# A change to a kernel

A Trainium2 kernel in raw Bass. Each change is traced through the code before it is run; then its result is given, and at the end why.

## The inputs

From the reference program:

~~~python
kernel_name = 'mk_adj_resnorm_d2_adj_r2_de5e19'
_drawn_inputs = setup_inputs
def setup_inputs(seed: int=0):
    np.random.seed(seed)
    _w = jnp.asarray
    def _rec_inputs():
        import jax
        import jax.numpy as jnp
        _gk = jax.random.key(seed)
        x = -9.806e-05 + 1 * jax.random.normal(jax.random.fold_in(_gk, 1), (2048, 64), jnp.float32)
        _a = jax.random.bernoulli(jax.random.fold_in(_gk, 2), 0.000976562, (2048, 2048))
        _af = _a.astype(jnp.float32)
        adj = _af
        return (x, adj)
    x, adj = _rec_inputs()
    def _L0_gnn_setup():
        import jax, jax.numpy as jnp
        import numpy as np
        N, D_IN, D_OUT = (4096, 64, 64)
        MAX_NEIGH = 100
        DECAY = 0.5
        key = jax.random.key(seed)
        k1, k2, k3, k4 = jax.random.split(key, 4)
        stdv = 1.0 / np.sqrt(D_OUT)
        inputs = {'input': jax.random.normal(k1, (N, D_IN), dtype=jnp.float32), 'adj': jax.random.randint(k2, (N, N), 0, 2).astype(jnp.float32), 'weight': jax.random.uniform(k3, (D_IN, D_OUT), minval=-stdv, maxval=stdv, dtype=jnp.float32), 'bias': jax.random.uniform(k4, (D_OUT,), minval=-stdv, maxval=stdv, dtype=jnp.float32)}
        return inputs
    _L0_gnn_all = _L0_gnn_setup()
    _L0_gnn_in = {k: v for k, v in _L0_gnn_all.items() if k in ('weight', 'bias')}
    del _L0_gnn_all
    def _L1_gnn_setup():
        import jax, jax.numpy as jnp
        import numpy as np
        N, D_IN, D_OUT = (8192, 64, 64)
        AVG_DEG = 32.0
        L2_EPS = 1e-12
        key = jax.random.key(seed)
        kx, ka, kw, kb = jax.random.split(key, 4)
        X = jax.random.normal(kx, (N, D_IN), dtype=jnp.float32)
        adj = (jax.random.uniform(ka, (N, N)) < AVG_DEG / N).astype(jnp.float32)
        bound = 1.0 / np.sqrt(2 * D_IN)
        W = jax.random.uniform(kw, (2 * D_IN, D_OUT), dtype=jnp.float32, minval=-bound, maxval=bound)
        b = jax.random.uniform(kb, (D_OUT,), dtype=jnp.float32, minval=-bound, maxval=bound)
        return {'X': X, 'adj': adj, 'W': W, 'b': b}
    _L1_gnn_all = _L1_gnn_setup()
    _L1_gnn_in = {k: v for k, v in _L1_gnn_all.items() if k in ('W', 'b')}
    del _L1_gnn_all
    return {'x': x, 'adj': adj, 'L0_gnn_weight': _L0_gnn_in['weight'], 'L0_gnn_bias': _L0_gnn_in['bias'], 'L1_gnn_W': _L1_gnn_in['W'], 'L1_gnn_b': _L1_gnn_in['b']}
def setup_inputs(seed=0):
    import zlib
    import numpy as np
    out = dict(_drawn_inputs(seed))
    spreads = {}
    factors = {'L1_gnn_b': 3.942}
    for name, (base, spread) in spreads.items():
        noise = np.random.default_rng([zlib.crc32(name.encode()), seed]).standard_normal(out[name].shape)
        drawn = base * np.exp(spread * noise) if base else spread * noise
        out[name] = jnp.asarray(drawn.astype(out[name].dtype))
    for name, factor in factors.items():
        out[name] = (out[name] * factor).astype(out[name].dtype)
    return out
~~~

## The kernel

This version passes the check below. Parts that the changes do not touch are left out, as marked.

~~~python
from contextlib import ExitStack
import concourse.bass as bass
from concourse import mybir
P = 128
N, D = 2048, 64
NB = N // P
PARTS = 3
PD = PARTS * D
CH = 512
RT = CH // P
PAIRS = N // (2 * CH)
QB = 4
UNITS = 2 * NB // QB
RING = 8
WRING = 4
LAG = 3
PT = 2 * RT
SECOND = NB
FINISH = SECOND + LAG + 1
TS = 256
NEIGH = 100
EXP1 = 128
LN_EPS = 1e-5
SS_MIN = 1e-24
GENERAL_STEPS = (12, 20)
SUP_SCALE = 2.0 ** (127 - NEIGH)
LAYER1 = [(0, 0), (0, 1), (1, 0), (0, 2), (0, 3), (1, 1), (0, 4), (1, 2), (0, 5), (1, 3), (1, 4), (1, 5)]
LAST = 1
ALU = mybir.AluOpType
ACT = mybir.ActivationFunctionType
AX_X = mybir.AxisListType.X
F32 = mybir.dt.float32
BF16 = mybir.dt.bfloat16
I16 = mybir.dt.int16
I32 = mybir.dt.int32
def build(nc, x, adj, w0, b0, w1, b1, out):
    with ExitStack() as ctx:
        def sb(name, shape, dt):
            return ctx.enter_context(nc.sbuf_tensor(name, shape, dt))
        def psum(name, shape, dt):
            return ctx.enter_context(nc.psum_tensor(name, shape, dt))
        def sem(name):
            return ctx.enter_context(nc.semaphore(name))
# ... lines 44 to 46 left out
        xs = sb("xs", [P, NB, D], F32)
        xb = sb("xb", [P, NB, D], F32)
        xT = sb("xT", [P, NB // 2, P], F32)
        sup32 = sb("sup32", [P, NB, D], F32)
        left32 = sb("left32", [P, NB, D], F32)
        sup = sb("sup", [P, NB, PD], BF16)
        x1 = sb("x1", [P, NB, D], F32)
        x1T = sb("x1T", [P, PT // 2, P], F32)
        yu = sb("yu", [P, NB, 2, D], F32)
        ysp = sb("ysp", [P, NB, PD + 2], BF16)
# ... lines 57 to 60 left out
        wd0 = sb("wd0", [P, 2, D], F32)
        wd1 = sb("wd1", [P, 2, 2, D], F32)
        b0row = sb("b0row", [P, D], F32)
        b1row = sb("b1row", [P, D], F32)
        t0 = sb("t0", [P, 2 * PT, D], F32)
# ... lines 66 to 68 left out
        root = sb("root", [P, 2, 2 * PT], F32)
        small = sb("small", [P, 4, 2 * PT], F32)
        outs = sb("outs", [P, NB, D], F32)
# ... lines 72 to 75 left out
        weighted = sb("weighted", [P, 1], I32)
        def over_stage(k):
            return stage[:, k, :, :].rearrange("p r n -> p (r n)")
# ... lines 79 to 84 left out
        tmp = psum("tmp", [P, 2, CH], F32)
# ... lines 86 to 88 left out
        x_loaded = [sem(f"x_loaded{h}") for h in range(2)]
        w0_loaded = sem("w0_loaded")
        par_loaded = sem("par_loaded")
        adj_loaded = [sem(f"adj_loaded{i}") for i in range(RING)]
        wd_zeroed = sem("wd_zeroed")
        zeroed = sem("zeroed")
        ident32_ready = sem("ident32_ready")
        consts = sem("consts")
        xT_done = sem("xT_done")
        xT_ready = sem("xT_ready")
        sup_done = sem("sup_done")
        sup_steps = sem("sup_steps")
        sup_left = sem("sup_left")
        biased = sem("biased")
        scaled = sem("scaled")
        added = sem("added")
        squared = sem("squared")
        normed = sem("normed")
        summed = sem("summed")
        centred = sem("centred")
        spreads = sem("spreads")
        sup_ready = sem("sup_ready")
        tmp_full = sem("tmp_full")
        tmp_read = sem("tmp_read")
        cnt_done = [sem(f"cnt_done{i}") for i in range(2)]
        w_ready = [sem(f"w_ready{i}") for i in range(2)]
        w_used = [sem(f"w_used{i}") for i in range(2)]
        acc_read = sem("acc_read")
        x1_ready = sem("x1_ready")
        y_ready = sem("y_ready")
# ... lines 119 to 140 left out
        stored = sem("stored")
        groups = [(p, NB // 2 - 1 - k, c) for p in range(PAIRS) for k in range(NB // 2) for c in range(2)]
        fills = []
        for i, g in enumerate(groups):
            if i == FINISH + 5:
                fills += [("x1T", 0)]
            if i == FINISH + 6:
                fills += [("yu", 0, 0), ("yu", 0, 1)]
            fills.append(("adj", g))
        fills += [("x1T", 1), ("yu", 1, 0), ("yu", 1, 1)]
        fills += [("odd",)]
        number = {f: i for i, f in enumerate(fills)}
        def unit(p, bp, c):
            return p * UNITS + (NB // QB - 1 - bp // 2) * 2 + c
        def nth(p, b):
            return p * NB + NB - 1 - b
        x_v = x.rearrange("(t p) d -> p t d", p=P)
        out_v = out.rearrange("(t p) d -> p t d", p=P)
        adj_v = adj.rearrange("(c r p) (q n) -> c q p r n", r=RT, p=P, n=QB * P)
        block = ctx.enter_context(nc.Block())
        @block.sync
        def _(sp):
            for h in (1, 0):
                sp.dma_start(xs[:, h * PT:(h + 1) * PT, :], x_v[:, h * PT:(h + 1) * PT, :]).then_inc(x_loaded[h], 16)
            for p in range(PAIRS):
                for q in range(NB // QB):
                    for c in range(2):
                        u = p * UNITS + 2 * q + c
                        if u >= RING:
                            v = u - RING
                            old = (v // UNITS, 2 * (NB // QB - 1 - v % UNITS // 2), v % 2)
                            sp.wait_ge(tmp_full, number[("adj", old)] + 1)
                            sp.wait_ge(looked, groups.index(old) + 1)
                        sp.dma_start(stage[:, u % RING, :, :],
                                     adj_v[2 * p + c, NB // QB - 1 - q]).then_inc(adj_loaded[u % RING], 16)
            for g in range(2):
                sp.wait_ge(out_ready, g + 1)
                sp.dma_start(out_v[:, g * PT:(g + 1) * PT, :],
                             outs[:, g * PT:(g + 1) * PT, :]).then_inc(stored, 16)
            sp.wait_ge(stored, 32)
            sp.wait_ge(weighted_ready, 1)
            with sp.If(sp.value_load(weighted[0:1, 0:1]) > 0):
                sp.wait_ge(g_start, 1)
                for layer in range(2):
                    with sp.Fori(0, NB) as t:
                        n = t + layer * NB
                        sp.wait_ge(g_done, n + 1)
                        sp.dma_start(g_adj, adj[bass.ds(t * P, P), :]).then_inc(g_loaded, 16)
                        if layer == 1:
                            sp.wait_ge(g_done, n + 2)
                            sp.dma_start(out[bass.ds(t * P, P), :], outs[:, 0, :]).then_inc(g_stored, 16)
                sp.wait_ge(g_stored, 16 * (NB + 1))
        @block.gpsimd
        def _(pool):
            nc.gpsimd.memset(ident32[:], 0.0).then_inc(zeroed, 1)
            nc.gpsimd.memset(ident16[:], 0.0).then_inc(zeroed, 1)
            nc.gpsimd.memset(suffix[:], -float(EXP1)).then_inc(zeroed, 1)
            nc.gpsimd.memset(rest[:], -float(EXP1)).then_inc(zeroed, 1)
            def select(t, op, fill, s=1):
                return nc.gpsimd.affine_select(out=t[:, :], in_=t[:, :], compare_op=op, fill=fill, base=0,
                                               pattern=[[-s, P]], channel_multiplier=s)
            pool.wait_ge(zeroed, 4)
            select(ident32, ALU.not_equal, 1.0).then_inc(ident32_ready, 1)
            select(ident16, ALU.not_equal, 1.0).then_inc(consts, 1)
            pool.wait_ge(consts, 1)
            select(suffix, ALU.is_ge, 0.0).then_inc(consts, 1)
            select(rest, ALU.is_ge, 0.0, -1).then_inc(consts, 1)
            pool.wait_ge(consts, 3)
            select(suffix, ALU.not_equal, float(EXP1 * NEIGH)).then_inc(consts, 1)
            select(rest, ALU.not_equal, -float(EXP1 * (NEIGH + 1))).then_inc(consts, 1)
            nc.gpsimd.memset(ysp[:, :, PD:PD + 2], 1.0).then_inc(consts, 1)
            for p in range(PAIRS):
                for c in range(2):
                    pool.wait_ge(cnt_done[c], (p + 1) * NB)
                for b in range(p * PT, (p + 1) * PT):
                    d = adjT[:, b, b * P:(b + 1) * P]
                    nc.gpsimd.tensor_tensor(d, d, ident16[:, :], ALU.add).then_inc(diag_ready, 1)
                pool.wait_ge(tmp_read, number[("yu", p, 1)] + 1)
                u = yu[:, p * PT:(p + 1) * PT, 1, :]
                nc.gpsimd.tensor_tensor(u, u, b1row[:, :].unsqueeze(1).to_broadcast([P, PT, D]),
                                        ALU.add).then_inc(biased, 1)
            pool.wait_ge(biased, PAIRS)
            for g, step in LAYER1:
                v = slice(PT * g, PT * g + PT)
                if step == 0:
                    pool.wait_ge(scaled, g + 1)
                    nc.gpsimd.tensor_tensor(t0[:, v, :], t0[:, v, :], yu[:, v, 1, :], ALU.add).then_inc(added, 1)
                if step == 2 and g < LAST:
                    pool.wait_ge(normed, g + 1)
                    nc.gpsimd.tensor_tensor(t0[:, v, :], t0[:, v, :], x1[:, v, :], ALU.add).then_inc(summed, 1)
        @block.scalar
        def _(act):
            act.wait_ge(wd_zeroed, 2)
            for h in range(2):
                act.dma_start(wd0[h * D:(h + 1) * D, h, :], w0).then_inc(w0_loaded, 16)
            act.dma_start(b0row[:, :], b0.partition_broadcast(P)).then_inc(par_loaded, 16)
            act.dma_start(b1row[:, :], b1.partition_broadcast(P)).then_inc(par_loaded, 16)
            for h in range(2):
                act.dma_start(wd1[h * D:(h + 1) * D, h, 0, :], w1[D:2 * D, :]).then_inc(par_loaded, 16)
                act.dma_start(wd1[h * D:(h + 1) * D, h, 1, :], w1[0:D, :]).then_inc(par_loaded, 16)
            for k, h in enumerate((1, 0)):
                act.wait_ge(xT_done, k + 1)
                nc.scalar.copy(xT[:, 4 * h:4 * h + 4, :],
                               acc[:, 2 * h:2 * h + 2, :].rearrange("p a (b n) -> p (a b) n", n=P)).then_inc(xT_ready, 1)
            for k, h in enumerate((1, 0)):
                v = slice(h * PT, (h + 1) * PT)
                act.wait_ge(sup_done, k + 1)
                nc.scalar.activation(sup32[:, v, :], acc[:, 4 + 2 * h:6 + 2 * h, :].rearrange("p a (b d) -> p (a b) d", d=D),
                                     ACT.Copy, scale=SUP_SCALE).then_inc(sup_steps, 1)
                act.wait_ge(sup_steps, 3 * k + 1)
                nc.scalar.copy(sup[:, v, 0:D], sup32[:, v, :]).then_inc(sup_steps, 1)
                act.wait_ge(sup_left, k + 1)
                nc.scalar.copy(sup[:, v, D:2 * D], left32[:, v, :]).then_inc(sup_steps, 1)
            def take_root(n, k, v):
                act.wait_ge(to_root, n + 1)
                nc.scalar.activation(root[:, k, v], var[:, k, v], ACT.Sqrt).then_inc(rooted, 1)
            for p in range(PAIRS):
                for b in reversed(range(NB)):
                    for c in range(2):
                        n = nth(p, b)
                        act.wait_ge(cnt_done[c], n + 1)
                        if n >= WRING:
                            act.wait_ge(w_used[c], n - WRING + 1)
                        nc.scalar.activation(wts[:, c, b % WRING, :].bitcast(I16), cnt[:, c, :],
                                             ACT.Relu).then_inc(w_ready[c], 1)
                    if p == 1 and b == NB - 3 - LAG:
                        take_root(0, 0, slice(0, PT))
            take_root(1, 0, slice(0, PT))
            n = 2
            for g, step in LAYER1:
                v = slice(PT * g, PT * g + PT)
                if step == 0:
                    act.wait_ge(added, g + 1)
                    nc.scalar.activation(t1[:, v, :], t0[:, v, :], ACT.Relu).then_inc(squared, 1)
                    act.wait_ge(squared, 2 * g + 1)
                    nc.scalar.activation(t2[:, v, :], t1[:, v, :], ACT.Square).then_inc(squared, 1)
                if step == 1 or step == 4:
                    take_root(n, 1 if step == 1 else 0, v)
                    n += 1
                if step == 3:
                    act.wait_ge(centred, g + 1)
                    nc.scalar.activation(t1[:, v, :], t2[:, v, :], ACT.Square).then_inc(spreads, 1)
            act.wait_ge(weighted_ready, 1)
            with act.If(act.value_load(weighted[0:1, 0:1]) > 0):
                with act.Fori(0, 3 * NB) as n:
                    act.wait_ge(g_to_root, n + 1)
                    nc.scalar.activation(root[:, 0, 0:1], var[:, 0, 0:1], ACT.Sqrt).then_inc(g_rooted, 1)
        @block.vector
        def _(dve):
            steps = [0]
            def link(ins):
                steps[0] += 1
                ins.then_inc(chain, 1)
                dve.wait_ge(chain, steps[0])
            roots = [0]
            def tmp_bank(f):
                n = number[f]
                dve.wait_ge(tmp_full, n + 1)
                return tmp[:, n % 2, :]
            def spread(v):
                return v.unsqueeze(2).to_broadcast([P, v.shape[1], D])
            def inverse_root(k, v):
                roots[0] += 1
                dve.wait_ge(rooted, roots[0])
                y, h = small[:, 2, v], small[:, 3, v]
                link(nc.vector.reciprocal(y, root[:, k, v]))
                link(nc.vector.tensor_tensor(h, y, y, ALU.mult))
                link(nc.vector.scalar_tensor_tensor(out=h, in0=h, scalar=-0.5, in1=var[:, k, v],
                                                    op0=ALU.mult, op1=ALU.mult))
                link(nc.vector.scalar_tensor_tensor(out=h, in0=h, scalar=1.5, in1=y, op0=ALU.add, op1=ALU.mult))
                return spread(h)
            def center(v):
                link(nc.vector.reduce_sum(small[:, 0, v], t0[:, v, :], AX_X))
                link(nc.vector.scalar_tensor_tensor(out=t2[:, v, :], in0=spread(small[:, 0, v]), scalar=-1.0 / D,
                                                    in1=t0[:, v, :], op0=ALU.mult, op1=ALU.add))
            def variance(k, v):
                link(nc.vector.tensor_tensor(t1[:, v, :], t2[:, v, :], t2[:, v, :], ALU.mult))
                link(nc.vector.reduce_sum(small[:, 1, v], t1[:, v, :], AX_X))
                nc.vector.tensor_scalar(var[:, k, v], small[:, 1, v], 1.0 / D, LN_EPS,
                                        ALU.mult, ALU.add).then_inc(to_root, 1)
            def finish_layer0(p, step):
                v, w = slice(0, PT), slice(p * PT, (p + 1) * PT)
                if step == 0:
                    for c in range(2):
                        dve.wait_ge(w_used[c], (p + 1) * NB)
                        sums = acc[:, c * RT:(c + 1) * RT, 0:PD].rearrange("p t (k d) -> p t d k", k=PARTS)
                        nc.vector.reduce_sum(t0[:, c * RT:(c + 1) * RT, :], sums, AX_X).then_inc(acc_read, 1)
                if step == 1:
                    dve.wait_ge(acc_read, 2 * p + 2)
                    link(nc.vector.tensor_tensor(t0[:, v, :], t0[:, v, :], xb[:, w, :], ALU.add))
                    center(v)
                if step == 2:
                    variance(0, v)
                if step == 4:
                    r = inverse_root(0, v)
                    nc.vector.tensor_tensor(x1[:, w, :], t2[:, v, :], r, ALU.mult).then_inc(x1_ready, 1)
                if step == 5:
                    bank = tmp_bank(("x1T", p))
                    nc.vector.tensor_copy(x1T[:, :, :], bank.rearrange("p (k n) -> p k n", k=4)).then_inc(tmp_read, 1)
                if step == 6:
                    for h in range(2):
                        bank = tmp_bank(("yu", p, h))
                        t = p * PT + h * RT
                        nc.vector.tensor_copy(yu[:, t:t + RT, :, :],
                                              bank.rearrange("p (t s d) -> p t s d", t=RT, s=2)).then_inc(tmp_read, 1)
                    dve.wait_ge(tmp_read, number[("yu", p, 1)] + 1)
                if step == 7:
                    link(nc.vector.tensor_copy(ysp[:, w, 0:D], yu[:, w, 0, :]))
                    link(nc.vector.tensor_tensor(t0[:, v, :], yu[:, w, 0, :], ysp[:, w, 0:D], ALU.subtract))
                    link(nc.vector.tensor_copy(ysp[:, w, D:2 * D], t0[:, v, :]))
                    nc.vector.tensor_tensor(ysp[:, w, 2 * D:3 * D], t0[:, v, :], ysp[:, w, D:2 * D],
                                            ALU.subtract).then_inc(y_ready, 1)
            def look(i):
                if i > 0:
                    dve.wait_ge(looked, i)
                p, bp, c = groups[i]
                a = stage[:, unit(p, bp, c) % RING, 2 * (1 - bp % 2):2 * (1 - bp % 2) + 2, :]
                nc.vector.scalar_tensor_tensor(out=verdict[:, :].rearrange("p (r n) -> p r n", r=2), in0=a, scalar=1.0,
                                               in1=a, op0=ALU.is_equal, op1=ALU.not_equal,
                                               accum_out=odd[:, i:i + 1]).then_inc(looked, 1)
            nc.vector.memset(wd0[:], 0.0).then_inc(wd_zeroed, 1)
            nc.vector.memset(wd1[:], 0.0).then_inc(wd_zeroed, 1)
            for i, g in enumerate(groups):
                p, bp, c = g
                if i in (1, 3):
                    k = i // 2
                    v = slice((1 - k) * PT, (2 - k) * PT)
                    dve.wait_ge(sup_steps, 3 * k + 2)
                    nc.vector.tensor_tensor(left32[:, v, :], sup32[:, v, :], sup[:, v, 0:D],
                                            ALU.subtract).then_inc(sup_left, 1)
                    dve.wait_ge(sup_steps, 3 * k + 3)
                    nc.vector.tensor_tensor(sup[:, v, 2 * D:3 * D], left32[:, v, :], sup[:, v, D:2 * D],
                                            ALU.subtract).then_inc(sup_ready, 1)
                if i == 6:
                    dve.wait_ge(par_loaded, 16 * 6)
                    dve.wait_ge(x_loaded[0], 16)
                    dve.wait_ge(x_loaded[1], 16)
                    link(nc.vector.tensor_tensor(xb[:, :, :], xs[:, :, :],
                                                 b0row[:, :].unsqueeze(1).to_broadcast([P, NB, D]), ALU.add))
                if i >= FINISH:
                    finish_layer0(0, i - FINISH)
                bank = tmp_bank(("adj", g))
                i0 = (2 * p + c) * CH
                nc.vector.tensor_scalar(adjT[:, 2 * bp:2 * bp + 2, i0:i0 + CH],
                                        bank.bitcast(BF16).rearrange("p (k n) -> p k n", k=2), 0.0, None,
                                        ALU.not_equal).then_inc(tmp_read, 1)
                look(i)
            nc.vector.memset(ones[:, :], 1.0).then_inc(odd_ready, 1)
            dve.wait_ge(looked, len(groups))
            nc.vector.reduce_sum(odd_sum[:, :], odd[:, :], AX_X).then_inc(odd_ready, 1)
            for step in range(8):
                finish_layer0(1, step)
            bank = tmp_bank(("odd",))
            nc.vector.tensor_copy(weighted[0:1, :], bank[0:1, 0:1]).then_inc(tmp_read, 1)
            dve.wait_ge(tmp_read, len(fills))
            nc.vector.sem_inc(weighted_ready, 1)
            def layer1(g, step):
                v = slice(PT * g, PT * g + PT)
                a, b, c = t0[:, v, :], t1[:, v, :], t2[:, v, :]
                if step == 0:
                    for q in (2 * g, 2 * g + 1):
                        u = slice(RT * q, RT * q + RT)
                        dve.wait_ge(agg_done, q + 1)
                        nc.vector.tensor_scalar(small[:, 2, u], agg[q][:, :, PD], 1.0, None,
                                                ALU.max).then_inc(chain, 1)
                        nc.vector.reduce_sum(t0[:, u, :], agg[q][:, :, 0:PD].rearrange("p t (k d) -> p t d k", k=PARTS),
                                             AX_X).then_inc(chain, 1)
                    steps[0] += 4
                    dve.wait_ge(chain, steps[0])
                    link(nc.vector.reciprocal(small[:, 3, v], small[:, 2, v]))
                    nc.vector.tensor_tensor(a, a, spread(small[:, 3, v]), ALU.mult).then_inc(scaled, 1)
                if step == 1:
                    dve.wait_ge(squared, 2 * g + 2)
                    link(nc.vector.reduce_sum(small[:, 0, v], c, AX_X))
                    nc.vector.tensor_scalar(var[:, 1, v], small[:, 0, v], SS_MIN, None, ALU.max).then_inc(to_root, 1)
                if step == 2:
                    r = inverse_root(1, v)
                    nc.vector.tensor_tensor(a, b, r, ALU.mult).then_inc(normed, 1)
                if step == 3:
                    if g == LAST:
                        dve.wait_ge(normed, g + 1)
                        link(nc.vector.tensor_tensor(a, a, x1[:, v, :], ALU.add))
                    else:
                        dve.wait_ge(summed, g + 1)
                    link(nc.vector.reduce_sum(small[:, 0, v], a, AX_X))
                    nc.vector.scalar_tensor_tensor(out=c, in0=spread(small[:, 0, v]), scalar=-1.0 / D, in1=a,
                                                   op0=ALU.mult, op1=ALU.add).then_inc(centred, 1)
                if step == 4:
                    dve.wait_ge(spreads, g + 1)
                    link(nc.vector.reduce_sum(small[:, 1, v], b, AX_X))
                    nc.vector.tensor_scalar(var[:, 0, v], small[:, 1, v], 1.0 / D, LN_EPS,
                                            ALU.mult, ALU.add).then_inc(to_root, 1)
                if step == 5:
                    dve.wait_ge(centred, g + 1)
                    r = inverse_root(0, v)
                    nc.vector.tensor_tensor(outs[:, v, :], c, r, ALU.mult).then_inc(out_ready, 1)
            for g, step in LAYER1:
                layer1(g, step)
            def general(layer, t):
                n, k = t + layer * NB, [0]
                base = 1 + layer * GENERAL_STEPS[0] * NB
                def glink(ins):
                    k[0] += 1
                    ins.then_inc(g_chain, 1)
                    dve.wait_ge(g_chain, t * GENERAL_STEPS[layer] + (base + k[0]))
                def groot(m):
                    dve.wait_ge(g_rooted, m + 1)
                    y, h = small[:, 2, 0:1], small[:, 3, 0:1]
                    glink(nc.vector.reciprocal(y, root[:, 0, 0:1]))
                    glink(nc.vector.tensor_tensor(h, y, y, ALU.mult))
                    glink(nc.vector.scalar_tensor_tensor(out=h, in0=h, scalar=-0.5, in1=var[:, 0, 0:1],
                                                         op0=ALU.mult, op1=ALU.mult))
                    glink(nc.vector.scalar_tensor_tensor(out=h, in0=h, scalar=1.5, in1=y, op0=ALU.add, op1=ALU.mult))
                    return h
                def gnorm(m, dst, done):
                    glink(nc.vector.reduce_sum(small[:, 0, 0:1], a, AX_X))
                    glink(nc.vector.scalar_tensor_tensor(out=c, in0=small[:, 0, 0:1].to_broadcast([P, D]),
                                                         scalar=-1.0 / D, in1=a, op0=ALU.mult, op1=ALU.add))
                    glink(nc.vector.tensor_tensor(b, c, c, ALU.mult))
                    glink(nc.vector.reduce_sum(small[:, 1, 0:1], b, AX_X))
                    nc.vector.tensor_scalar(var[:, 0, 0:1], small[:, 1, 0:1], 1.0 / D, LN_EPS,
                                            ALU.mult, ALU.add).then_inc(g_to_root, 1)
                    r = groot(m)
                    if layer == 1:
                        dve.wait_ge(g_stored, t * 16 + 16)
                    nc.vector.tensor_scalar(dst, c, r, None, ALU.mult).then_inc(done, 1)
                a, b, c = t0[:, 0, :], t1[:, 0, :], t2[:, 0, :]
                dve.wait_ge(g_loaded, n * 16 + 16)
                if layer == 0:
                    glink(nc.vector.tensor_scalar(g_keep, g_adj, 0.0, 0.5, ALU.is_equal, ALU.max))
                    glink(nc.vector.tensor_tensor_scan(g_decay[:, ::-1], g_keep[:, ::-1], g_least, 1.0,
                                                       ALU.mult, ALU.max))
                    nc.vector.tensor_tensor(g_wts, g_decay1, g_decay, ALU.subtract).then_inc(g_operand, 1)
                else:
                    nc.vector.tensor_copy(g_wts, g_adj).then_inc(g_operand, 1)
# ... lines 476 to 483 left out
                else:
# ... lines 485 to 493 left out
                    glink(nc.vector.reduce_sum(small[:, 0, 0:1], b, AX_X))
                    nc.vector.tensor_scalar(var[:, 0, 0:1], small[:, 0, 0:1], SS_MIN, None, ALU.max).then_inc(g_to_root, 1)
                    r = groot(t * 2 + NB)
                    glink(nc.vector.scalar_tensor_tensor(out=a, in0=a, scalar=r,
                                                         in1=x1[:, bass.ds(t, 1), :].rearrange("p t d -> p (t d)"),
                                                         op0=ALU.mult, op1=ALU.add))
                    gnorm(t * 2 + NB + 1, outs[:, 0, :], g_done)
                assert k[0] == GENERAL_STEPS[layer], k[0]
            dve.wait_ge(weighted_ready, 1)
            with dve.If(dve.value_load(weighted[0:1, 0:1]) > 0):
                dve.wait_ge(stored, 32)
                nc.vector.sem_inc(g_stored, 16)
                nc.vector.memset(g_least, 2.0 ** -NEIGH).then_inc(g_done, 1)
                nc.vector.tensor_scalar(g_sup[:, :, :], sup32[:, :, :], 2.0 / SUP_SCALE, None, ALU.mult).then_inc(g_chain, 1)
                nc.vector.memset(g_ends, 1.0).then_inc(g_start, 1)
                dve.wait_ge(g_start, 1)
                dve.wait_ge(g_done, 1)
# ... lines 511 to 513 left out
                dve.wait_ge(g_x1, 1)
                nc.vector.tensor_copy(xT[:, :, :], acc[:, 0:RT, :].rearrange("p a (b n) -> p (a b) n", n=P)).then_inc(g_x1, 1)
                dve.wait_ge(g_x1, 3)
                yv = acc[:, :, :].rearrange("p k (t s d) -> p (k t) s d", t=2, s=2)
                nc.vector.tensor_copy(g_y[:, :, 0:D], yv[:, :, 0, :]).then_inc(g_y_done, 1)
                nc.vector.memset(g_y[:, :, D:D + 2], 1.0).then_inc(g_y_done, 1)
                nc.vector.tensor_tensor(yu[:, :, 1, :], yv[:, :, 1, :],
                                        b1row[:, :].unsqueeze(1).to_broadcast([P, NB, D]), ALU.add).then_inc(g_y_done, 1)
                dve.wait_ge(g_y_done, 3)
                with dve.Fori(0, NB) as t:
                    general(1, t)
        @block.tensor
        def _(pe):
            def tmp_bank(f):
                n = number[f]
                if n >= 2:
                    pe.wait_ge(tmp_read, n - 1)
                return tmp[:, n % 2, :]
            def transpose_adj(i):
                p, bp, c = groups[i]
                u = unit(p, bp, c)
                pe.wait_ge(adj_loaded[u % RING], 16 * (u // RING + 1))
                bank = tmp_bank(("adj", groups[i])).bitcast(BF16)
                halves = stage[:, u % RING, :, :].bitcast(BF16)
                for k in range(2):
                    for r in range(RT):
                        j0 = ((2 * bp + k) % QB) * P
                        last = nc.tensor.transpose(bank[:, k * CH + r * P:k * CH + (r + 1) * P],
                                                   halves[:, r, 2 * j0 + 1:2 * (j0 + P):2], ident16[:, :])
                last.then_inc(tmp_full, 1)
            def count(p, b, c):
                n = nth(p, b)
                i0 = (2 * p + c) * CH
                if n >= 1:
                    pe.wait_ge(w_ready[c], n)
                pe.wait_ge(tmp_read, number[("adj", (p, b // 2, c))] + 1)
                if b < NB - 1:
                    nc.tensor.matmul(cnt[:, c, :], rest[:, :], adjT[:, b + 1, i0:i0 + CH], start=False, stop=False,
                                     skip_group_check=True)
                nc.tensor.matmul(cnt[:, c, :], suffix[:, :], adjT[:, b, i0:i0 + CH], start=(b == NB - 1), stop=True,
                                 skip_group_check=True).then_inc(cnt_done[c], 1)
            def weigh(p, b, c):
                n = nth(p, b)
                pe.wait_ge(w_ready[c], n + 1)
                if p == 0 and b in (NB - 1, PT - 1):
                    pe.wait_ge(sup_ready, 1 if b >= PT else 2)
                if b == NB - 1 and p > 0:
                    pe.wait_ge(acc_read, 2 * (p - 1) + c + 1)
                for r in range(RT):
                    last = nc.tensor.matmul(acc[:, c * RT + r, 0:PD], wts[:, c, b % WRING, r * P:(r + 1) * P],
                                            sup[:, b, :], start=(b == NB - 1 and r % 2 == 0), stop=(b == 0),
                                            skip_group_check=True)
                last.then_inc(w_used[c], 1)
            def transpose_x1(p):
                pe.wait_ge(x1_ready, p + 1)
                bank = tmp_bank(("x1T", p))
                for k in range(4):
                    t = p * PT + 2 * k
                    last = nc.tensor.transpose(bank[:, k * P:(k + 1) * P],
                                               x1[:, t:t + 2, :].rearrange("p t d -> p (t d)"), ident32[:, :])
                last.then_inc(tmp_full, 1)
            def multiply_x1(p):
                pe.wait_ge(par_loaded, 16 * 6)
                pe.wait_ge(tmp_read, number[("x1T", p)] + 1)
                for h in range(2):
                    bank = tmp_bank(("yu", p, h))
                    for k in range(2):
                        last = nc.tensor.matmul(bank[:, k * TS:(k + 1) * TS], x1T[:, 2 * h + k, :],
                                                wd1[:, :, :, :].rearrange("p t s d -> p (t s d)"),
                                                start=True, stop=True)
                    last.then_inc(tmp_full, 1)
            def general(layer, t):
                n = t + layer * NB
# ... lines 587 to 597 left out
            def aggregate(g, half):
                for r in range(RT):
                    t = g * RT + r
                    for b in range(half * PT, half * PT + PT):
                        last = nc.tensor.matmul(agg[g][:, r, 0:PD + 1], adjT[:, b, t * P:(t + 1) * P],
                                                ysp[:, b, 0:PD + 1], start=(b == 0 and r % 2 == 0),
                                                stop=(b == NB - 1), skip_group_check=True)
                if half == 1:
                    last.then_inc(agg_done, 1)
            pe.wait_ge(ident32_ready, 1)
            for n, h in enumerate((1, 0)):
                pe.wait_ge(x_loaded[h], 16)
                for k in range(4):
                    t = h * PT + 2 * k
# ... lines 612 to 638 left out
            for n in range(len(blocks) - LAG, len(blocks)):
                weigh(*blocks[n], 0)
                weigh(*blocks[n], 1)
            pe.wait_ge(y_ready, 1)
            pe.wait_ge(diag_ready, PT)
            aggregate(0, 0)
            pe.wait_ge(acc_read, 2 * PAIRS)
            aggregate(1, 0)
            aggregate(2, 0)
            transpose_x1(1)
            multiply_x1(1)
            pe.wait_ge(odd_ready, 2)
            nc.tensor.matmul(tmp_bank(("odd",))[0:1, 0:1], odd_sum[:, :], ones[:, :], start=True,
                             stop=True).then_inc(tmp_full, 1)
            pe.wait_ge(tmp_read, len(fills))
            aggregate(3, 0)
            pe.wait_ge(y_ready, 2)
            pe.wait_ge(diag_ready, NB)
            for g in range(NB // RT):
                aggregate(g, 1)
            pe.wait_ge(weighted_ready, 1)
# ... lines 660 to 676 left out
_INS = ['x', 'adj', 'L0_gnn_weight', 'L0_gnn_bias', 'L1_gnn_W', 'L1_gnn_b']
_OUTS = [((N, D), 'float32')]
def kernel(**inputs):
# ... lines 680 to 685 left out
    for name in _INS:
        a = _np.ascontiguousarray(inputs[name])
        arrays[f"in_{name}_dram"] = a
        args.append(nc.dram_tensor(f"in_{name}_dram", a.shape, _mybir.dt.from_np(a.dtype), kind="ExternalInput").ap())
    for i, (shape, dtype) in enumerate(_OUTS):
        dt = _mybir.dt.from_np(_np.dtype(dtype))
        args.append(nc.dram_tensor(f"out_{i}_dram", shape, dt, kind="ExternalOutput").ap())
# ... lines 693 to 696 left out
~~~

## The check

Each version is built for the chip and then run in the instruction-level simulator with its race detector on. The run must end, and the outputs must be finite and agree with the reference within bounds. A version can fail by a data race, a semaphore race, a deadlock, NaN or inf, wrong values, a read of memory that it has not written, or a refusal by the build. The simulator fills memory that was never written with NaN and refuses most reads of bytes that still belong to an earlier tile.

## Change 1, to the kernel above

~~~diff
--- before.py
+++ after.py
@@ -24,8 +24,14 @@
 SS_MIN = 1e-24
 GENERAL_STEPS = (12, 20)
 SUP_SCALE = 2.0 ** (127 - NEIGH)
-LAYER1 = [(0, 0), (0, 1), (1, 0), (0, 2), (0, 3), (1, 1), (0, 4), (1, 2), (0, 5), (1, 3), (1, 4), (1, 5)]
-LAST = 1
+BATCHES = [(0, 2), (2, 3), (3, 4)]
+LAYER1 = [(0, 0), (0, 1), (1, 0), (0, 2), (0, 3), (1, 1), (2, 0), (0, 4), (1, 2), (2, 1), (0, 5), (1, 3), (2, 2),
+          (1, 4), (2, 3), (1, 5), (2, 4), (2, 5)]
+LAST = len(BATCHES) - 1
+X1_BLOCK = NB - 4 - LAG - 1
+LOOKS = {i: [] for i in range(2 * NB)}
+for k in range(2 * NB):
+    LOOKS[min(max(k, 4 + k // 2 if k < 8 else k), 2 * NB - 1)].append(k)
 ALU = mybir.AluOpType
 ACT = mybir.ActivationFunctionType
 AX_X = mybir.AxisListType.X
@@ -99,6 +105,11 @@
         sup_done = sem("sup_done")
         sup_steps = sem("sup_steps")
         sup_left = sem("sup_left")
+        xb_ready = sem("xb_ready")
+        act_warm = sem("act_warm")
+        resid = sem("resid")
+        y_cast = sem("y_cast")
+        y_left = sem("y_left")
         biased = sem("biased")
         scaled = sem("scaled")
         added = sem("added")
@@ -109,7 +120,7 @@
         spreads = sem("spreads")
         sup_ready = sem("sup_ready")
         tmp_full = sem("tmp_full")
-        tmp_read = sem("tmp_read")
+        tmp_read = {e: sem(f"tmp_read_{e}") for e in ("dve", "act")}
         cnt_done = [sem(f"cnt_done{i}") for i in range(2)]
         w_ready = [sem(f"w_ready{i}") for i in range(2)]
         w_used = [sem(f"w_used{i}") for i in range(2)]
@@ -150,6 +161,9 @@
         fills += [("x1T", 1), ("yu", 1, 0), ("yu", 1, 1)]
         fills += [("odd",)]
         number = {f: i for i, f in enumerate(fills)}
+        reader = ["act" if f in (("x1T", 0), ("yu", 0, 0), ("yu", 0, 1), ("yu", 1, 1)) else "dve" for f in fills]
+        def wait_read(eng, n):
+            eng.wait_ge(tmp_read[reader[n]], reader[:n + 1].count(reader[n]))
         def unit(p, bp, c):
             return p * UNITS + (NB // QB - 1 - bp // 2) * 2 + c
         def nth(p, b):
@@ -173,11 +187,11 @@
                             sp.wait_ge(looked, groups.index(old) + 1)
                         sp.dma_start(stage[:, u % RING, :, :],
                                      adj_v[2 * p + c, NB // QB - 1 - q]).then_inc(adj_loaded[u % RING], 16)
-            for g in range(2):
+            for g, (first, end) in enumerate(BATCHES):
+                v = slice(RT * first, RT * end)
                 sp.wait_ge(out_ready, g + 1)
-                sp.dma_start(out_v[:, g * PT:(g + 1) * PT, :],
-                             outs[:, g * PT:(g + 1) * PT, :]).then_inc(stored, 16)
-            sp.wait_ge(stored, 32)
+                sp.dma_start(out_v[:, v, :], outs[:, v, :]).then_inc(stored, 16)
+            sp.wait_ge(stored, 16 * len(BATCHES))
             sp.wait_ge(weighted_ready, 1)
             with sp.If(sp.value_load(weighted[0:1, 0:1]) > 0):
                 sp.wait_ge(g_start, 1)
@@ -209,19 +223,36 @@
             select(suffix, ALU.not_equal, float(EXP1 * NEIGH)).then_inc(consts, 1)
             select(rest, ALU.not_equal, -float(EXP1 * (NEIGH + 1))).then_inc(consts, 1)
             nc.gpsimd.memset(ysp[:, :, PD:PD + 2], 1.0).then_inc(consts, 1)
+            pool.wait_ge(par_loaded, 16 * 6)
+            for h in range(2):
+                pool.wait_ge(x_loaded[h], 16)
+            nc.gpsimd.tensor_tensor(xb[:, :, :], xs[:, :, :], b0row[:, :].unsqueeze(1).to_broadcast([P, NB, D]),
+                                    ALU.add).then_inc(xb_ready, 1)
             for p in range(PAIRS):
+                if p == 0:
+                    pool.wait_ge(xb_ready, 1)
+                    pool.wait_ge(acc_read, 2)
+                    nc.gpsimd.tensor_tensor(t0[:, 0:PT, :], t0[:, 0:PT, :], xb[:, 0:PT, :], ALU.add).then_inc(resid, 1)
                 for c in range(2):
                     pool.wait_ge(cnt_done[c], (p + 1) * NB)
                 for b in range(p * PT, (p + 1) * PT):
                     d = adjT[:, b, b * P:(b + 1) * P]
                     nc.gpsimd.tensor_tensor(d, d, ident16[:, :], ALU.add).then_inc(diag_ready, 1)
-                pool.wait_ge(tmp_read, number[("yu", p, 1)] + 1)
+                for h in range(2):
+                    wait_read(pool, number[("yu", p, h)])
                 u = yu[:, p * PT:(p + 1) * PT, 1, :]
                 nc.gpsimd.tensor_tensor(u, u, b1row[:, :].unsqueeze(1).to_broadcast([P, PT, D]),
                                         ALU.add).then_inc(biased, 1)
+                if p == 0:
+                    w, y = slice(0, PT), yu[:, 0:PT, 0, :]
+                    pool.wait_ge(y_cast, 1)
+                    nc.gpsimd.tensor_tensor(left32[:, w, :], y, ysp[:, w, 0:D], ALU.subtract).then_inc(y_left, 1)
+                    pool.wait_ge(y_cast, 2)
+                    nc.gpsimd.tensor_tensor(ysp[:, w, 2 * D:3 * D], left32[:, w, :], ysp[:, w, D:2 * D],
+                                            ALU.subtract).then_inc(y_ready, 1)
             pool.wait_ge(biased, PAIRS)
             for g, step in LAYER1:
-                v = slice(PT * g, PT * g + PT)
+                v = slice(RT * BATCHES[g][0], RT * BATCHES[g][1])
                 if step == 0:
                     pool.wait_ge(scaled, g + 1)
                     nc.gpsimd.tensor_tensor(t0[:, v, :], t0[:, v, :], yu[:, v, 1, :], ALU.add).then_inc(added, 1)
@@ -233,6 +264,7 @@
             act.wait_ge(wd_zeroed, 2)
             for h in range(2):
                 act.dma_start(wd0[h * D:(h + 1) * D, h, :], w0).then_inc(w0_loaded, 16)
+            nc.scalar.activation(root[0:D, 1, 0:1], wd0[0:D, 1, 0:1], ACT.Sqrt).then_inc(act_warm, 1)
             act.dma_start(b0row[:, :], b0.partition_broadcast(P)).then_inc(par_loaded, 16)
             act.dma_start(b1row[:, :], b1.partition_broadcast(P)).then_inc(par_loaded, 16)
             for h in range(2):
@@ -254,6 +286,14 @@
             def take_root(n, k, v):
                 act.wait_ge(to_root, n + 1)
                 nc.scalar.activation(root[:, k, v], var[:, k, v], ACT.Sqrt).then_inc(rooted, 1)
+            def act_bank(f):
+                return tmp[:, number[f] % 2, :]
+            def take_products(p, h):
+                t = p * PT + h * RT
+                act.wait_ge(tmp_full, number[("yu", p, h)] + 1)
+                nc.scalar.copy(yu[:, t:t + RT, :, :],
+                               act_bank(("yu", p, h)).rearrange("p (t s d) -> p t s d", t=RT, s=2))\
+                    .then_inc(tmp_read["act"], 1)
             for p in range(PAIRS):
                 for b in reversed(range(NB)):
                     for c in range(2):
@@ -263,12 +303,27 @@
                             act.wait_ge(w_used[c], n - WRING + 1)
                         nc.scalar.activation(wts[:, c, b % WRING, :].bitcast(I16), cnt[:, c, :],
                                              ACT.Relu).then_inc(w_ready[c], 1)
+                        if p == 1 and b == X1_BLOCK - 1 and c == 0:
+                            take_products(0, 0)
+                            take_products(0, 1)
                     if p == 1 and b == NB - 3 - LAG:
                         take_root(0, 0, slice(0, PT))
+                    if p == 1 and b == X1_BLOCK:
+                        act.wait_ge(tmp_full, number[("x1T", 0)] + 1)
+                        nc.scalar.copy(x1T[:, :, :], act_bank(("x1T", 0)).rearrange("p (k n) -> p k n", k=4))\
+                            .then_inc(tmp_read["act"], 1)
+                    if p == 1 and b == X1_BLOCK - 1:
+                        for h in range(2):
+                            wait_read(act, number[("yu", 0, h)])
+                        nc.scalar.copy(ysp[:, 0:PT, 0:D], yu[:, 0:PT, 0, :]).then_inc(y_cast, 1)
+                    if p == 1 and b == X1_BLOCK - 3:
+                        act.wait_ge(y_left, 1)
+                        nc.scalar.copy(ysp[:, 0:PT, D:2 * D], left32[:, 0:PT, :]).then_inc(y_cast, 1)
             take_root(1, 0, slice(0, PT))
+            take_products(1, 1)
             n = 2
             for g, step in LAYER1:
-                v = slice(PT * g, PT * g + PT)
+                v = slice(RT * BATCHES[g][0], RT * BATCHES[g][1])
                 if step == 0:
                     act.wait_ge(added, g + 1)
                     nc.scalar.activation(t1[:, v, :], t0[:, v, :], ACT.Relu).then_inc(squared, 1)
@@ -327,24 +382,27 @@
                         nc.vector.reduce_sum(t0[:, c * RT:(c + 1) * RT, :], sums, AX_X).then_inc(acc_read, 1)
                 if step == 1:
                     dve.wait_ge(acc_read, 2 * p + 2)
-                    link(nc.vector.tensor_tensor(t0[:, v, :], t0[:, v, :], xb[:, w, :], ALU.add))
+                    if p == 0:
+                        dve.wait_ge(resid, 1)
+                    else:
+                        link(nc.vector.tensor_tensor(t0[:, v, :], t0[:, v, :], xb[:, w, :], ALU.add))
                     center(v)
                 if step == 2:
                     variance(0, v)
                 if step == 4:
                     r = inverse_root(0, v)
                     nc.vector.tensor_tensor(x1[:, w, :], t2[:, v, :], r, ALU.mult).then_inc(x1_ready, 1)
-                if step == 5:
+                if step == 5 and p == 1:
                     bank = tmp_bank(("x1T", p))
-                    nc.vector.tensor_copy(x1T[:, :, :], bank.rearrange("p (k n) -> p k n", k=4)).then_inc(tmp_read, 1)
-                if step == 6:
+                    nc.vector.tensor_copy(x1T[:, :, :], bank.rearrange("p (k n) -> p k n", k=4)).then_inc(tmp_read["dve"], 1)
+                if step == 6 and p == 1:
+                    bank = tmp_bank(("yu", p, 0))
+                    t = p * PT
+                    nc.vector.tensor_copy(yu[:, t:t + RT, :, :],
+                                          bank.rearrange("p (t s d) -> p t s d", t=RT, s=2)).then_inc(tmp_read["dve"], 1)
                     for h in range(2):
-                        bank = tmp_bank(("yu", p, h))
-                        t = p * PT + h * RT
-                        nc.vector.tensor_copy(yu[:, t:t + RT, :, :],
-                                              bank.rearrange("p (t s d) -> p t s d", t=RT, s=2)).then_inc(tmp_read, 1)
-                    dve.wait_ge(tmp_read, number[("yu", p, 1)] + 1)
-                if step == 7:
+                        wait_read(dve, number[("yu", p, h)])
+                if step == 7 and p == 1:
                     link(nc.vector.tensor_copy(ysp[:, w, 0:D], yu[:, w, 0, :]))
                     link(nc.vector.tensor_tensor(t0[:, v, :], yu[:, w, 0, :], ysp[:, w, 0:D], ALU.subtract))
                     link(nc.vector.tensor_copy(ysp[:, w, D:2 * D], t0[:, v, :]))
@@ -371,41 +429,36 @@
                     dve.wait_ge(sup_steps, 3 * k + 3)
                     nc.vector.tensor_tensor(sup[:, v, 2 * D:3 * D], left32[:, v, :], sup[:, v, D:2 * D],
                                             ALU.subtract).then_inc(sup_ready, 1)
-                if i == 6:
-                    dve.wait_ge(par_loaded, 16 * 6)
-                    dve.wait_ge(x_loaded[0], 16)
-                    dve.wait_ge(x_loaded[1], 16)
-                    link(nc.vector.tensor_tensor(xb[:, :, :], xs[:, :, :],
-                                                 b0row[:, :].unsqueeze(1).to_broadcast([P, NB, D]), ALU.add))
                 if i >= FINISH:
                     finish_layer0(0, i - FINISH)
                 bank = tmp_bank(("adj", g))
                 i0 = (2 * p + c) * CH
                 nc.vector.tensor_scalar(adjT[:, 2 * bp:2 * bp + 2, i0:i0 + CH],
                                         bank.bitcast(BF16).rearrange("p (k n) -> p k n", k=2), 0.0, None,
-                                        ALU.not_equal).then_inc(tmp_read, 1)
-                look(i)
+                                        ALU.not_equal).then_inc(tmp_read["dve"], 1)
+                for k in LOOKS[i]:
+                    look(k)
             nc.vector.memset(ones[:, :], 1.0).then_inc(odd_ready, 1)
             dve.wait_ge(looked, len(groups))
             nc.vector.reduce_sum(odd_sum[:, :], odd[:, :], AX_X).then_inc(odd_ready, 1)
             for step in range(8):
                 finish_layer0(1, step)
             bank = tmp_bank(("odd",))
-            nc.vector.tensor_copy(weighted[0:1, :], bank[0:1, 0:1]).then_inc(tmp_read, 1)
-            dve.wait_ge(tmp_read, len(fills))
+            nc.vector.tensor_copy(weighted[0:1, :], bank[0:1, 0:1]).then_inc(tmp_read["dve"], 1)
+            wait_read(dve, len(fills) - 1)
             nc.vector.sem_inc(weighted_ready, 1)
             def layer1(g, step):
-                v = slice(PT * g, PT * g + PT)
+                v = slice(RT * BATCHES[g][0], RT * BATCHES[g][1])
                 a, b, c = t0[:, v, :], t1[:, v, :], t2[:, v, :]
                 if step == 0:
-                    for q in (2 * g, 2 * g + 1):
+                    for q in range(*BATCHES[g]):
                         u = slice(RT * q, RT * q + RT)
                         dve.wait_ge(agg_done, q + 1)
                         nc.vector.tensor_scalar(small[:, 2, u], agg[q][:, :, PD], 1.0, None,
                                                 ALU.max).then_inc(chain, 1)
                         nc.vector.reduce_sum(t0[:, u, :], agg[q][:, :, 0:PD].rearrange("p t (k d) -> p t d k", k=PARTS),
                                              AX_X).then_inc(chain, 1)
-                    steps[0] += 4
+                        steps[0] += 2
                     dve.wait_ge(chain, steps[0])
                     link(nc.vector.reciprocal(small[:, 3, v], small[:, 2, v]))
                     nc.vector.tensor_tensor(a, a, spread(small[:, 3, v]), ALU.mult).then_inc(scaled, 1)
@@ -501,7 +554,7 @@
                 assert k[0] == GENERAL_STEPS[layer], k[0]
             dve.wait_ge(weighted_ready, 1)
             with dve.If(dve.value_load(weighted[0:1, 0:1]) > 0):
-                dve.wait_ge(stored, 32)
+                dve.wait_ge(stored, 16 * len(BATCHES))
                 nc.vector.sem_inc(g_stored, 16)
                 nc.vector.memset(g_least, 2.0 ** -NEIGH).then_inc(g_done, 1)
                 nc.vector.tensor_scalar(g_sup[:, :, :], sup32[:, :, :], 2.0 / SUP_SCALE, None, ALU.mult).then_inc(g_chain, 1)
@@ -527,7 +580,7 @@
             def tmp_bank(f):
                 n = number[f]
                 if n >= 2:
-                    pe.wait_ge(tmp_read, n - 1)
+                    wait_read(pe, n - 2)
                 return tmp[:, n % 2, :]
             def transpose_adj(i):
                 p, bp, c = groups[i]
@@ -546,7 +599,7 @@
                 i0 = (2 * p + c) * CH
                 if n >= 1:
                     pe.wait_ge(w_ready[c], n)
-                pe.wait_ge(tmp_read, number[("adj", (p, b // 2, c))] + 1)
+                wait_read(pe, number[("adj", (p, b // 2, c))])
                 if b < NB - 1:
                     nc.tensor.matmul(cnt[:, c, :], rest[:, :], adjT[:, b + 1, i0:i0 + CH], start=False, stop=False,
                                      skip_group_check=True)
@@ -574,7 +627,7 @@
                 last.then_inc(tmp_full, 1)
             def multiply_x1(p):
                 pe.wait_ge(par_loaded, 16 * 6)
-                pe.wait_ge(tmp_read, number[("x1T", p)] + 1)
+                wait_read(pe, number[("x1T", p)])
                 for h in range(2):
                     bank = tmp_bank(("yu", p, h))
                     for k in range(2):
@@ -650,7 +703,8 @@
             pe.wait_ge(odd_ready, 2)
             nc.tensor.matmul(tmp_bank(("odd",))[0:1, 0:1], odd_sum[:, :], ones[:, :], start=True,
                              stop=True).then_inc(tmp_full, 1)
-            pe.wait_ge(tmp_read, len(fills))
+            for n in (len(fills) - 2, len(fills) - 1):
+                wait_read(pe, n)
             aggregate(3, 0)
             pe.wait_ge(y_ready, 2)
             pe.wait_ge(diag_ready, NB)
~~~

### Trace

1. Hunks in order.
 - Constants: BATCHES, an 18-entry LAYER1, LAST=2, X1_BLOCK=16-4-3-1=8, LOOKS.
 - New semaphores xb_ready, act_warm, resid, y_cast, y_left; `tmp_read` becomes two semaphores, dve and act.
 - `reader`/`wait_read` map fill numbers to counts.
 - SP stores three slices of `outs`; `stored` reaches 48.
 - Pool takes xb, the residual add in t0[0:8], and two subtractions for ysp (left32 as scratch).
 - ACT gets a warming Sqrt, reads of fills x1T0, yu00, yu01, yu11, and two casts into ysp[0:8].
 - DVE drops those for p=0 and the xb block; looks are delayed; layer 1 runs over batches.
 - PE waits go through `wait_read`.

2. LOOKS by hand: k=0,1 give i=4; k=2,3 give 5; 4,5 give 6; 6,7 give 7; k=8 gives 8, then k=i to 31. Order is kept, so `dve.wait_ge(looked, i)` is a chain. Each k<=i, so `tmp_full` for group i already proves that group k's stage bytes landed. Does SP overwrite stage too early? Unit 8 has v=0, old=(0,6,0), index 2, and waits `looked` >= 3, the last group of that unit. All eight p=0 units load without a wait, so the delay closes no cycle.

3. Fill numbers: groups 0..24 are 0..24; x1T0=25; group 25=26; yu00=27, yu01=28; group 26=29; group 31=34; x1T1=35, yu10=36, yu11=37, odd=38. ACT reads 25, 27, 28, 37, giving counts 1..4; the rest are dve. ACT program order is x1T0 (b=8), yu00, yu01 (b=7), yu11 (after the loops), so the counts match. DVE order is also ascending.

4. Does waiting only for n-2 protect a bank? Fill 27 goes to bank 1 after act count 1 (fill 25). Fill 28 goes to bank 0 after fill 26 was read by DVE. Fill 29 goes to bank 1 after act count 2. Fill 37 waits for 35 (dve), fill 38 for 36 (dve). Each writer waits for the sole previous user of its bank. ACT and DVE hold opposite parities when both read: 25 against 24 or 26, 27 against 26, 28 against 29, 37 against 36. The Trainium skill's PSUM page makes same-bank access by two engines an error; no such pair arises. The end of PE waits for 37 and 38, which covers both banks.

5. xb on Pool: it waits `par_loaded` 96 (two rows plus four wd1 pieces) and both `x_loaded`. The p=1 DVE read of xb has no direct wait. Is it ordered? Pool waits `xb_ready` before the add that raises `resid`, and DVE waited `resid` in p=0 step 1. Ordered.

6. Residual: DVE raises `acc_read` twice at i=20, Pool waits 2 and adds, and DVE waits `resid` at i=21 before `center`. Pool needs nothing from later fills there. The next write of t0[0:8] is p=1 step 0, after linked readers.

7. Warm Sqrt reads wd0[0:64,1,0]. The DMAs write wd0[0:64,0,:] and wd0[64:128,1,:], disjoint from it. ACT has waited `wd_zeroed` 2, so the value is 0 and the root is 0. It writes root[0:64,1,0]; the later ACT write there is in step 1 of layer 1. Does an unwaited `act_warm` matter? The skill's ScalarE queue is strict FIFO, and the later write waits for `to_root`, downstream of later ACT completions such as `xT_ready`. Nobody reads the warm value.

8. y chain for p=0: ACT copies both yu halves, waits on its own `tmp_read` up to 3, casts to ysp 0:D, `y_cast` 1. Pool waits both yu reads, adds b1row to half 1 only, then left32 = y - ysp, `y_left` 1. ACT at b=5 waits for it and writes ysp D:2D, `y_cast` 2. Pool's second subtraction reads left32 and ysp after `y_cast` 2, which followed `y_left`. left32's old readers: ACT's sup copy raised `sup_steps`, waited by DVE; DVE's read raised `sup_ready`, PE waited for it before weighing, then `w_used`, then `acc_read` to Pool. Closed.

9. `y_ready` now has two producers, Pool first and DVE second. Can PE's `wait_ge(y_ready, 1)` be met by DVE's increment? PE issues `transpose_x1(1)` only after that wait, and DVE's p=1 step 5 waits for `tmp_full` >= 36. DVE's increment in step 7 is therefore after PE passed. Both meet at 2 later. No ambiguity. PE's reads of ysp[0:8] are covered transitively through Pool.

10. Cycles across PE, ACT and DVE. DVE step 4 at i=24 waits for root 1, which ACT takes after block n=21 (b=10). ACT waits for x1T0 after both weights of n=23, and PE must issue count 23 before `multiply_x1(0)`, whose wait needs that read. ACT reads yu00 after c=0 of n=24; PE must issue count(24,0) before the transpose of group 26 (fill 29, needs fill 27 read). The PE main loop lies in left-out lines, so the relative place of these calls is not printed.

11. What bounds it: the printed FINISH=20 forces weigh(15) before group 22, so groups run at most three ahead of iteration 18. With a lead of two, fill 25 comes at iteration 23 and `multiply_x1(0)` at 24, after count 23. The products are read between c=0 and c=1, consistent with a PE order that puts count(24,0) first. No printed line contradicts it; it remains the open risk. At b=5, `y_left` needs only Pool work whose waits (`cnt_done` 16, yu reads, `y_cast` 1) are already met, so that wait drains.

12. Tail: ACT `take_root(1,...)` then `take_products(1, 1)` waits for `tmp_full` 38. PE reaches fill 37 after fill 35 is read by DVE in step 5, and fill 36 is free after fill 34. DVE step 6 copies yu10 and then waits for act count 4. Pool's p=1 bias waits for both readers. x1T in p=1 is overwritten only after `tmp_full` 36, behind PE's earlier multiply.

13. Layer 1: batches cover tiles 0:8, 8:12, 12:16. Roots requested by steps 1 and 4 run (0,1),(1,1),(0,4),(2,1),(1,4),(2,4). Uses in steps 2 and 5 run (0,2),(1,2),(0,5),(2,2),(1,5),(2,5), the same order with the same k. `squared` is 2 per batch, in order 0,1,2. `summed` comes for g=0,1; g=2 adds on DVE after `normed` 3. `steps[0] += 2` per q matches two increments; batch 0 gives 4, the others 2. `agg_done` waits are 2, 3, 4. Pool, ACT and DVE follow the same list: ACT's (2,0) waits `added` 3, available before DVE's (0,4) needs anything beyond `spreads` 1. Closed.

14. Operands: Pool touches SBUF only (xb, t0, yu, left32, ysp). ACT reads fp32 PSUM and writes SBUF. The splitting arithmetic is unchanged in meaning. Stores: `stored` 48 is used by SP and by the conditional path; parts of general are left out and bear on nothing here.

15. Weighing: data and semaphore orders close on printed lines. The riskiest new access is ACT's read of the yu0 banks in the weight stream, closed for data by `act.wait_ge(tmp_full, number[("yu", p, h)] + 1)` and for reuse by `wait_read(pe, n - 2)`. Only a hang from the unprinted PE loop order stays possible. The forecast is a pass, with deadlock as the alternative.

Verdict before the run: it passes the check (chance of passing: 79 in 100).

### Result

The version passed the check.

## Why change 1 passed

A near version failed with a data race:

~~~text
RaceCondition: Single-core race (core 0)
WRITE(wd0) without proper synchronization with prior op READ(wd0) which is Activation instruction #1, but this WRITE is only synchronized with Activation instructions through #0. The current op is SDMA packets on HWDGE queue of Activation (qActDynamicHW) engines 0,1,2,3,4,5,6,7,8,9,10,11,12,13,14,15 (#0 on engine 0).
Prior Instruction I-218 : ACT Activation wait:S[wd_zeroed]>=2 out=[dt.float32@root_set+16:[[32, 128], [1, 1]]] in=[dt.float32@wd0_set:[[128, 128], [1, 1]], 0, 1, 0] func=ActivationFunctionType.Sqrt  update:S[act_warm]++1
[cut]
~~~

From that version to this one (the hunks that bear on the fault; 2 others are left out):

~~~diff
--- before.py
+++ after.py
@@ -262,7 +263,7 @@
         def _(act):
             act.wait_ge(wd_zeroed, 2)
-            nc.scalar.activation(root[:, 1, 0:1], wd0[:, 0, 0:1], ACT.Sqrt).then_inc(act_warm, 1)
             for h in range(2):
                 act.dma_start(wd0[h * D:(h + 1) * D, h, :], w0).then_inc(w0_loaded, 16)
+            nc.scalar.activation(root[0:D, 1, 0:1], wd0[0:D, 1, 0:1], ACT.Sqrt).then_inc(act_warm, 1)
             act.dma_start(b0row[:, :], b0.partition_broadcast(P)).then_inc(par_loaded, 16)
             act.dma_start(b1row[:, :], b1.partition_broadcast(P)).then_inc(par_loaded, 16)
~~~

The easiest place to break was the new warm-up on ACT. `wd0` is zeroed by DVE, then filled by two DMAs from ACT's own queue. The passing line reads `wd0[0:D, 1, 0:1]`, partitions 0 to 63 of half 1. The DMAs write `wd0[h * D:(h + 1) * D, h, :]`: partitions 0 to 63 of half 0, and partitions 64 to 127 of half 1. No byte is shared, and `act.wait_ge(wd_zeroed, 2)` orders the read behind the memset.

The near version issued the Sqrt before the DMAs and read `wd0[:, 0, 0:1]`, all 128 partitions of half 0. The h=0 DMA overwrites half of those bytes, and nothing waits for `act_warm`. The message names that pair: the WRITE of `wd0` is synchronized with Activation instructions only through #0, while the read is #1.

The rule, from the message: issue order on ACT does not order a later DMA behind an earlier activation's read. The Trainium skill's page on the sequencer fits, since engine instructions are queued while the sequencer goes on. Disjoint bytes are what cure it. Moving the Sqrt below the DMAs while keeping the old slice would leave the overlap unordered (not run).

The rest rests on per-reader counts: `wait_read` counts only fills of the same reader, in that reader's program order.

The trace in hindsight. The forecast was right. Step 7 closed the real risk with the right slices, though step 15 named the yu0 bank reads as riskiest. One false count: step 13, "`agg_done` waits are 2, 3, 4"; the loop waits for `q + 1`, so 1, 2, 3, 4, and the trace gives only the last of each batch. That does no harm. Steps 10 and 11 rested on the unprinted PE loop, and "with a lead of two" was a guess. The pass settles that this order neither hangs nor races in the simulator; it settles nothing about the chip.

To carry over. When a dummy or warming instruction is added beside DMAs issued from the same engine, compare its exact partitions and columns with what those DMAs write, because issue order alone does not protect its read.
